# A change to a kernel

A Trainium2 kernel in Tile for eight cores. Each change is traced through the code before it is run; then its result is given, and at the end why.

## The inputs

From the reference program:

~~~python
kernel_name = 'mk_flamingo_gated_d1_seqx_r8_996d9e'
~~~

The reference program's inputs, by name, type and shape, before any split over the cores:

~~~text
x: bfloat16 [64, 128, 128]
ctx_768: bfloat16 [64, 120, 96]
g_xattn: bfloat16 [1]
g_ffn: bfloat16 [1]
L0_xattn_Wq: bfloat16 [128, 128]
L0_xattn_bq: bfloat16 [128]
L0_xattn_Wk: bfloat16 [96, 128]
L0_xattn_bk: bfloat16 [128]
L0_xattn_Wv: bfloat16 [96, 128]
L0_xattn_bv: bfloat16 [128]
L0_xattn_Wo: bfloat16 [128, 128]
L0_xattn_bo: bfloat16 [128]
L0_ffn_n1_w: bfloat16 [128]
L0_ffn_n2_w: bfloat16 [128]
L0_ffn_wq: bfloat16 [128, 128]
L0_ffn_wk: bfloat16 [128, 128]
L0_ffn_wv: bfloat16 [128, 128]
L0_ffn_wo: bfloat16 [128, 128]
L0_ffn_qn_w: bfloat16 [8]
L0_ffn_kn_w: bfloat16 [8]
L0_ffn_gate_w: bfloat16 [4, 128]
L0_ffn_e0_up: bfloat16 [256, 128]
L0_ffn_e0_down: bfloat16 [128, 256]
L0_ffn_e1_w1: bfloat16 [256, 128]
L0_ffn_e1_w2: bfloat16 [256, 128]
L0_ffn_e1_down: bfloat16 [128, 256]
L0_ffn_e2_l1: bfloat16 [256, 128]
L0_ffn_e2_l2: bfloat16 [256, 256]
L0_ffn_e2_l3: bfloat16 [256, 256]
L0_ffn_e2_l4: bfloat16 [128, 256]
L0_ffn_e3_down: bfloat16 [128, 128]
L0_ffn_e3_up: bfloat16 [256, 128]
L0_ffn_e3_out: bfloat16 [128, 256]
~~~

## The kernel

This version passes the check below.

~~~python
import numpy as np
import ml_dtypes
import concourse.tile as tile
from concourse import bass, mybir
AF = mybir.ActivationFunctionType
ALU = mybir.AluOpType
AX = mybir.AxisListType
BF = mybir.dt.bfloat16
F32 = mybir.dt.float32
FH = mybir.dt.float16
CORES = ("core_a", "core_b", "hbm")
NB = 8
GB = 2
NG = NB // GB
T = 128
C = 128
SK = 120
CC = 96
H = 16
HD = 8
SCALE = HD ** -0.5
LN_EPS = 1e-5
RMS_EPS = 1.1920929e-07
BIG = 1e30
HUGE = 3.3895313892515355e38
def input_shard_spec():
    return {"x": (CORES, None, None), "ctx_768": (CORES, None, None)}
def const_tables():
    p = np.arange(128)
    eye = np.eye(128)
    e16 = (p[:, None] // 8 == np.arange(16)[None, :]).astype(np.float64)
    selw = np.zeros((128, 240))
    selw[:, 112:128] = e16
    selT = np.zeros((128, 8, 128))
    for b in range(8):
        selT[16 * b + p // 8, b, p] = 1.0
    cm = np.zeros((128, 4, 64))
    q = np.arange(64)
    cm[0:64] = (p[0:64, None] <= q[None, :])[:, None]
    on1 = np.zeros((128, 56))
    on1[:, 24:32] = 1.0
    on2 = np.zeros((128, 48))
    on2[0:64, 16:24] = 1.0
    on2[64:128, 24:32] = 1.0
    bf = lambda a: a.reshape(128, -1).astype(ml_dtypes.bfloat16)
    mask = (((p // 8) % 4)[:, None] == np.arange(4)[None, :]).astype(np.float32)
    rep = np.zeros((128, 128))
    rep[p % 8, p] = 1.0
    return {
        "f32": np.concatenate([mask, np.full((128, 4), -0.5, np.float32), np.full((128, 16), -1.0, np.float32)], axis=1),
        "fp16": eye.astype(np.float16),
        "eye": np.concatenate([bf(eye), bf(on1)], axis=1),
        "late": np.concatenate([bf(selw), bf(cm), bf(rep), bf(on2)], axis=1),
        "selT": bf(selT),
    }
def kernel(tc, ins, outs):
    nc = tc.nc
    out = outs[0]
    W = {k[3:]: v for k, v in ins.items() if k.startswith("L0_")}
    with (
        tc.sbuf_pool(name="const", bufs=1) as cst,
        tc.sbuf_pool(name="work", bufs=4) as wk,
        tc.sbuf_pool(name="prob", bufs=6) as pp,
        tc.psum_pool(name="pv", bufs=1) as ppv,
        tc.psum_pool(name="mm", bufs=3) as pmm,
    ):
        tab = {k: (nc.inline_tensor(v, name="tab_" + k), v.shape) for k, v in const_tables().items()}
        xs = cst.tile([T, NB, C], BF, name="xs")
        ys = cst.tile([SK, NB, CC], BF, name="ys")
        def load(eng, name, src, shape, dt):
            t = cst.tile(shape, dt, name=name)
            eng.dma_start(out=t[:], in_=src)
            return t
        def ctab(eng, k, dt):
            return load(eng, "k_" + k, tab[k][0][:, :], list(tab[k][1]), dt)
        def xload(g, eng):
            s = slice(g * GB, (g + 1) * GB)
            eng.dma_start(out=xs[:, s, :], in_=ins["x"][s].rearrange("b t c -> t b c"))
        def yload(g, eng):
            s = slice(g * GB, (g + 1) * GB)
            eng.dma_start(out=ys[:, s, :], in_=ins["ctx_768"][s].rearrange("b t c -> t b c"))
        def col(name, n=128, eng=None):
            return load(eng or nc.sync, "c_" + name, W[name][:].unsqueeze(1), [n, 1], BF)
        sy, po = nc.sync, nc.gpsimd
        def part(t, src, eng, a, b):
            eng.dma_start(out=t[:, a:b, :], in_=src[a:b].rearrange("b t c -> t b c"))
        x_in, y_in = ins["x"], ins["ctx_768"]
        part(xs, x_in, sy, 0, 2)
        part(ys, y_in, nc.scalar, 0, 2)
        eye = ctab(sy, "eye", BF)
        ident, on1 = eye[:, 0:128], eye[:, 128:184]
        kf = ctab(nc.scalar, "f32", F32)
        mask, pw4, pw1 = kf[:, 0:4], kf[:, 4:8], kf[:, 8:24]
        wx = {}
        for n, r, e in (("Wk", CC, sy), ("Wv", CC, po), ("Wq", C, po)):
            wx[n] = load(e, "x" + n, W["xattn_" + n][:, :], [r, 128], BF)
        identh = ctab(sy, "fp16", FH)
        bk_b = col("xattn_bk")
        bq_b = col("xattn_bq")
        nc.scalar.preload_act_table_set("natural_log_exp_and_others")
        part(xs, x_in, sy, 2, 8)
        part(ys, y_in, sy, 2, 8)
        gts = cst.tile([128, 2], BF, name="gts")
        po.dma_start(out=gts[:, 0:1], in_=ins["g_xattn"][:].partition_broadcast(128))
        po.dma_start(out=gts[:, 1:2], in_=ins["g_ffn"][:].partition_broadcast(128))
        wx["Wo"] = load(sy, "xWo", W["xattn_Wo"][:, :], [C, 128], BF)
        bv_b = col("xattn_bv")
        bo_r = load(sy, "bo_r", W["xattn_bo"][:].unsqueeze(0), [1, 128], BF)
        wn = {}
        def wload(n, rows, cols, eng):
            blk = max(1, rows // 128)
            p = min(rows, 128)
            wn[n] = load(eng, "n_" + n, W["ffn_" + n].rearrange("(k p) c -> p k c", p=p), [p, blk, cols], BF)
        n1_b = col("ffn_n1_w")
        for n in ("wq", "wk", "wv", "wo"):
            wload(n, 128, 128, sy)
        late = ctab(sy, "late", BF)
        selw, cmask, rep, on2 = late[:, 0:240], late[:, 240:496], late[:, 496:624], late[:, 624:672]
        qkn = cst.tile([8, 2], BF, name="qkn")
        for j, n in enumerate(("ffn_qn_w", "ffn_kn_w")):
            sy.dma_start(out=qkn[:, j:j + 1], in_=W[n][:].unsqueeze(1))
        selT_t = ctab(sy, "selT", BF)
        selT = selT_t[:].rearrange("p (b a) -> p b a", b=8)
        n2row = load(sy, "n2row", W["ffn_n2_w"][:].partition_broadcast(128), [128, 128], BF)
        wload("gate_w", 4, 128, sy)
        for n in ("e2_l1", "e3_up", "e0_up", "e1_w1", "e1_w2"):
            wload(n, 256, 128, sy)
        wload("e2_l2", 256, 256, sy)
        wload("e2_l3", 256, 256, sy)
        wload("e3_down", 128, 128, sy)
        for n in ("e0_down", "e1_down", "e2_l4", "e3_out"):
            wload(n, 128, 256, sy)
        warm = cst.tile([128, 512], BF, name="warm")
        nc.vector.memset(warm[:], 0.0)
        ones1 = cst.tile([1, 128], BF, name="ones1")
        nc.vector.memset(ones1[:], 1.0)
        pv2 = ppv.tile([128, 2, 2, T], F32, name="pv")
        def heat(n):
            for _ in range(n):
                nc.tensor.matmul(pv2[:], lhsT=warm[:, 0:128], rhs=warm[:], start=True, stop=True)
        cb = cst.tile([128, 4], F32, name="cb")
        for i, v in enumerate((LN_EPS, 0.0, RMS_EPS)):
            nc.vector.memset(cb[:, i:i + 1], v)
        vx = cst.tile([SK, 24 + NB * H * 32], FH, name="vx")
        vs = cst.tile([128, 24 + NB * H * 32], FH, name="vs")
        vz = cst.tile([128, 16 + NB * 8 * 32], FH, name="vz")
        def zero(t, margin, n, G):
            a = 0 if G == 0 else margin + G * GB * n * 32
            b = margin + (G + 1) * GB * n * 32
            nc.gpsimd.memset(t[:, a:b].bitcast(F32), 0.0)
        def blocks(t, margin, G, n, off, parts=slice(0, 128)):
            a = margin + G * GB * n * 32
            return t[parts, a:a + GB * n * 32].rearrange("p (n e) -> p n e", e=32)[:, :, off:off + 8]
        zero(vx, 24, H, 0)
        def fcol(src, name, parts=128):
            t = cst.tile([parts, 1], F32, name=name)
            nc.gpsimd.tensor_copy(t[:], src)
            return t
        bkc, bqc = fcol(bk_b[:], "bkc"), fcol(bq_b[:], "bqc")
        n1c = fcol(n1_b[:], "n1c")
        for G in range(1, NG):
            zero(vx, 24, H, G)
        for G in range(NG):
            zero(vs, 24, H, G)
            zero(vz, 16, 8, G)
        tg = cst.tile([128, 2], F32, name="tg")
        wT = {}
        wo_s = wx["Wo"]
        brow = cst.tile([1, 2, 128], BF, name="brow")
        wqk = cst.tile([128, 1], F32, name="wqk")
        yT = cst.tile([CC, NB, SK], BF, name="yT")
        kTx = cst.tile([128, NB, SK], FH, name="kTx")
        x1 = cst.tile([T, NB, C], F32, name="x1")
        mvx = cst.tile([T, NB, 2], F32, name="mvx")
        rsx = cst.tile([T, NB], F32, name="rsx")
        def grp(G):
            return slice(G * GB, (G + 1) * GB)
        def trans(dst, src, kparts):
            idn = identh if src.dtype == FH else ident
            nc.tensor.transpose(dst, src, idn[0:kparts, 0:kparts])
        def heads8(ap):
            return ap.rearrange("p b (h d) -> p (b h) d", d=8)
        def bn(dst, src):
            st = wk.tile([T, 6], F32, name="st")
            nc.vector.bn_stats(st[:], src)
            nc.vector.bn_aggr(dst, st[:])
        def rsqrt_act(dst, src, bias, scale=1.0):
            nc.scalar.activation(dst, src, AF.Ln, scale=scale, bias=cb[:, bias:bias + 1])
            nc.scalar.activation(dst, dst, AF.Exp, scale=-0.5)
        def masked(src):
            dst = wk.tile([128, GB, 4, T], FH, name="qbd")
            for j in range(4):
                nc.vector.tensor_scalar(dst[:, :, j, :], src, mask[:, j:j + 1], None, op0=ALU.mult)
            return dst
        qx, aTx, sop, aTs, mop = {}, {}, {}, {}, {}
        def x_stats(bs):
            for b in bs:
                bn(mvx[:, b, :], xs[:, b, :])
            yield
            rsqrt_act(rsx[:, bs[0]:bs[-1] + 1], mvx[:, bs[0]:bs[-1] + 1, 1], 0)
            yield
        def cross_pre(G):
            gs, bs = grp(G), range(G * GB, (G + 1) * GB)
            ps = pmm.tile([128, GB, 128], BF, name="mm")
            for i, b in enumerate(bs):
                trans(ps[0:CC, i, 0:SK], ys[:, b, :], SK)
            if G == 0:
                for _ in x_stats([0, 1]):
                    pass
            yield
            nc.vector.tensor_copy(yT[:, gs, :], ps[0:CC, :, 0:SK])
            xn = wk.tile([T, GB, C], FH, name="xn")
            for i, b in enumerate(bs):
                nc.vector.tensor_scalar(xn[:, i, :], xs[:, b, :], mvx[:, b, 0:1], rsx[:, b:b + 1],
                                        op0=ALU.subtract, op1=ALU.mult)
            yield
            ps = pmm.tile([128, GB, 128], FH, name="mm")
            for i in range(GB):
                trans(ps[:, i, :], xn[:, i, :], 128)
            kv = pmm.tile([128, 512], F32, name="mm")
            nc.tensor.matmul(kv[:, 0:GB * SK], lhsT=wx["Wk"][:], rhs=yT[:, gs, :], start=True, stop=True)
            yield
            xnT = wk.tile([C, GB, T], FH, name="xnT")
            nc.vector.tensor_copy(xnT[:], ps[:])
            nc.scalar.activation(kTx[:, gs, :], kv[:, 0:GB * SK].rearrange("p (b k) -> p b k", b=GB),
                                 AF.Identity, bias=bkc[:])
            yield
            ps = pmm.tile([128, GB, 128], F32, name="mm")
            nc.tensor.matmul(ps[:], lhsT=wx["Wq"][:], rhs=xnT[:], start=True, stop=True)
            for i, b in enumerate(bs):
                nc.tensor.matmul(kv[0:SK, 256 + 128 * i:384 + 128 * i], lhsT=yT[:, b, :], rhs=wx["Wv"][:],
                                 start=True, stop=True)
            yield
            qT = wk.tile([128, GB, T], FH, name="qT")
            nc.scalar.activation(qT[:], ps[:], AF.Identity, bias=bqc[:])
            yield
            qx[G] = masked(qT[:])
            nc.vector.tensor_copy(blocks(vx, 24, G, H, 0, slice(0, SK)),
                                  kv[0:SK, 256:512].rearrange("p (h d) -> p h d", d=8))
        def cross_S(G, i, half, s):
            for gi in range(2):
                g = 2 * half + gi
                r = slice(32 * g, 32 * g + 32)
                nc.tensor.matmul(s[0:SK, gi, :], lhsT=kTx[r, G * GB + i, :], rhs=qx[G][r, i, :, :],
                                 start=True, stop=True, tile_position=(32 * g, 0))
        def cross_PV(G, i, pv, sm, P):
            for dst, ones in ((pv, False), (sm, True)):
                for j in range(4):
                    for g in range(4):
                        p = 24 + ((G * GB + i) * H + 4 * g + j) * 32 - 8 * j
                        lhsT = on1[0:SK, 24 - 8 * j:56 - 8 * j] if ones else vx[0:SK, p:p + 32]
                        nc.tensor.matmul(dst[32 * g:32 * g + 32, :], lhsT=lhsT,
                                         rhs=P[g // 2][0:SK, g % 2, j * 128:(j + 1) * 128],
                                         start=(j == 0), stop=(j == 3), tile_position=(0, 32 * g),
                                         skip_group_check=True)
        def self_S(G, i, half, s):
            qbd, kn = sop[G][0:2]
            mm = nc.tensor.matmul
            for gi in range(2):
                g = 2 * half + gi
                r = slice(32 * g, 32 * g + 32)
                mm(s[:, gi, 0:256], lhsT=kn[r, i, :], rhs=qbd[r, i, :, 64:128], start=True, stop=True,
                   tile_position=(32 * g, 0), skip_group_check=True)
            for t in range(2):
                for gi in range(2):
                    g = 2 * half + gi
                    r = slice(32 * g, 32 * g + 32)
                    mm(s[64 * t:64 * t + 64, gi, 256:384], lhsT=kn[r, i, 0:64], rhs=qbd[r, i, t::2, 0:64],
                       start=True, stop=True, tile_position=(32 * g, 64 * t), skip_group_check=True)
        def self_mask(p):
            hi = p[64:128, :, 0:384].rearrange("p g (a q) -> p g a q", q=64)
            nc.gpsimd.affine_select(hi, hi, pattern=[[0, 2], [0, 6], [1, 64]], base=0, channel_multiplier=-1,
                                    compare_op=ALU.is_ge, fill=0.0)
            lo = p[0:64, :, 256:384]
            nc.vector.tensor_tensor(lo, lo, cmask[0:64].rearrange("p (g q) -> p g q", g=2), op=ALU.mult)
        def self_PV(G, i, pv, sm, P):
            b = G * GB + i
            mm = nc.tensor.matmul
            for dst, ones in ((pv, False), (sm, True)):
                for j in range(4):
                    for g in range(4):
                        p = 24 + (b * H + 4 * g + j) * 32 - 8 * j
                        lhsT = on1[:, 24 - 8 * j:56 - 8 * j] if ones else vs[:, p:p + 32]
                        mm(dst[32 * g:32 * g + 32, 64:128], lhsT=lhsT,
                           rhs=P[g // 2][:, g % 2, j * 64:(j + 1) * 64],
                           start=(j == 0), stop=(j == 3), tile_position=(0, 32 * g), skip_group_check=True)
                for c in range(2):
                    for g in range(4):
                        p = 16 + (b * 8 + 2 * g + c) * 32 - 16 * c
                        lhsT = on2[:, 16 - 16 * c:48 - 16 * c] if ones else vz[:, p:p + 32]
                        mm(dst[32 * g:32 * g + 32, 0:64], lhsT=lhsT,
                           rhs=P[g // 2][:, g % 2, 256 + 64 * c:320 + 64 * c],
                           start=(c == 0), stop=(c == 1), tile_position=(0, 32 * g), skip_group_check=True)
        def norm(slot, dst, scale=None):
            rec = wk.tile([128, T], F32, name="rec")
            nc.scalar.activation(rec[:], pv2[:, slot, 1], AF.Ln)
            nc.scalar.activation(rec[:], rec[:], AF.Exp, scale=-1.0)
            yield
            if scale is not None:
                nc.vector.scalar_tensor_tensor(dst, pv2[:, slot, 0], scale, rec[:], op0=ALU.mult, op1=ALU.mult)
            else:
                nc.vector.tensor_tensor(dst, pv2[:, slot, 0], rec[:], op=ALU.mult)
        def wtrans(n, scale=None, zero=False, dt=BF):
            src = wn[n]
            p, blk, cols = src.shape[0], src.shape[1], src.shape[2]
            kb = cols // 128
            t = cst.tile([128, kb, blk * p], dt, name="t_" + n)
            if zero:
                nc.gpsimd.memset(t[:, :, 0:32], 0.0)
            ps = pmm.tile([128, kb, blk * p], BF, name="mm")
            for k in range(kb):
                for b in range(blk):
                    trans(ps[:, k, b * p:(b + 1) * p], src[:, b, k * 128:(k + 1) * 128], p)
            yield
            if scale is not None:
                nc.vector.tensor_scalar(t[:], ps[:], scale, None, op0=ALU.mult)
            elif zero:
                nc.vector.tensor_copy(t[:, :, 32:], ps[:, :, 32:])
            else:
                nc.vector.tensor_copy(t[:], ps[:])
            wT[n] = t
            yield
        def consts():
            tge = cst.tile([128, 2], F32, name="tge")
            nc.scalar.activation(tge[:], gts[:], AF.Exp, scale=2.0)
            yield
            nc.vector.tensor_scalar(tge[:], tge[:], 1.0, None, op0=ALU.add)
            nc.vector.reciprocal(tg[:], tge[:])
            nc.vector.tensor_scalar(tg[:], tg[:], -2.0, 1.0, op0=ALU.mult, op1=ALU.add)
            ps = pmm.tile([128, 512], F32, name="mm")
            nc.tensor.matmul(ps[0:1, 0:128], lhsT=bv_b[:], rhs=wo_s[:], start=True, stop=True)
            yield
            bsum = cst.tile([1, 128], F32, name="bsum")
            nc.vector.tensor_tensor(bsum[:], bo_r[:], ps[0:1, 0:128], op=ALU.add)
            nc.vector.tensor_scalar(bsum[:], bsum[:], tg[0:1, 0:1], None, op0=ALU.mult)
            nc.vector.tensor_copy(brow[:, 0], bsum[:])
            nc.vector.tensor_tensor(brow[:, 1], bsum[:], brow[:, 0], op=ALU.subtract)
            yield
            for n in ("wq", "wk", "wv"):
                yield from wtrans(n, scale=n1c[:], dt=FH)
            yield from wtrans("wo", zero=True)
            ps = pmm.tile([128, 512], F32, name="mm")
            nc.tensor.matmul(ps[:, 0:2], lhsT=rep[0:8, :], rhs=qkn[:], start=True, stop=True)
            yield
            qkw = cst.tile([128, 2], F32, name="qkw")
            nc.vector.tensor_copy(qkw[:], ps[:, 0:2])
            nc.vector.tensor_tensor(wqk[:], qkw[:, 0:1], qkw[:, 1:2], op=ALU.mult)
        def moe_weights():
            for n in ("gate_w", "e2_l1", "e3_down", "e0_up", "e1_w1", "e2_l2", "e3_up", "e1_w2", "e2_l3"):
                yield from wtrans(n)
            for n in ("e0_down", "e1_down", "e3_out", "e2_l4"):
                yield from wtrans(n, zero=True)
        def chain_a(G):
            gs, bs = grp(G), range(G * GB, (G + 1) * GB)
            aT = aTx[G]
            ps = pmm.tile([T, GB, C], F32, name="mm")
            nc.tensor.matmul(ps[:], lhsT=ident, rhs=xs[:, gs, :], start=True, stop=False)
            for k in range(2):
                nc.tensor.matmul(ps[:], lhsT=ones1[:], rhs=brow[:, k].unsqueeze(1).to_broadcast([1, GB, 128]),
                                 start=False, stop=False)
            for i in range(GB):
                nc.tensor.matmul(ps[:, i, :], lhsT=aT[:, i, :], rhs=wo_s[:], start=False, stop=(i == GB - 1))
            yield
            nc.scalar.copy(x1[:, gs, :], ps[:])
            yield
            mv = wk.tile([T, GB, 2], F32, name="mv")
            for i, b in enumerate(bs):
                bn(mv[:, i, :], x1[:, b, :])
            rv = wk.tile([T, 2, GB], F32, name="rv")
            nc.vector.tensor_scalar(rv[:, 0], mv[:, :, 1], LN_EPS, None, op0=ALU.add)
            nc.vector.tensor_scalar(rv[:, 1], mv[:, :, 1], 1.0 + RMS_EPS, RMS_EPS * LN_EPS,
                                    op0=ALU.mult, op1=ALU.add)
            yield
            rsqrt_act(rv[:], rv[:], 1)
            yield
            hh = wk.tile([T, GB, C], FH, name="hh")
            for i, b in enumerate(bs):
                nc.vector.tensor_scalar(hh[:, i, :], x1[:, b, :], mv[:, i, 0:1], rv[:, 1, i:i + 1],
                                        op0=ALU.subtract, op1=ALU.mult)
            z = wk.tile([T, GB, C], F32, name="z")
            for i, b in enumerate(bs):
                nc.gpsimd.tensor_scalar(z[:, i, :], x1[:, b, :], mv[:, i, 0:1], rv[:, 0, i:i + 1],
                                        op0=ALU.subtract, op1=ALU.mult)
            yield
            ps = pmm.tile([128, GB, 128], FH, name="mm")
            for i in range(GB):
                trans(ps[:, i, :], hh[:, i, :], 128)
            yield
            hT = wk.tile([C, GB, T], FH, name="hT")
            nc.vector.tensor_copy(hT[:], ps[:])
            yield
            ps = pmm.tile([128, 2, GB, T], F32, name="mm")
            for a, n in enumerate(("wq", "wk")):
                nc.tensor.matmul(ps[:, a], lhsT=wT[n][:, 0, :], rhs=hT[:], start=True, stop=True)
            yield
            raw = wk.tile([128, 2, GB, T], FH, name="raw")
            nc.scalar.copy(raw[:], ps[:])
            ps = pmm.tile([128, 2, GB, 128], F32, name="mm")
            for i in range(GB):
                nc.tensor.matmul(ps[:, 0, i, :], lhsT=hT[:, i, :], rhs=wT["wv"][:, 0, :], start=True, stop=True)
            for i in range(GB):
                nc.tensor.matmul(ps[64:128, 1, i, :], lhsT=hT[:, i, 0:64], rhs=wT["wv"][:, 0, :],
                                 start=True, stop=True, tile_position=(0, 64))
            yield
            sq = wk.tile([128, 2, GB, T], FH, name="sq")
            nc.vector.tensor_tensor(sq[:], raw[:], raw[:], op=ALU.mult)
            nc.vector.tensor_copy(blocks(vs, 24, G, H, 0), heads8(ps[:, 0]))
            nc.gpsimd.tensor_copy(
                blocks(vz, 16, G, 8, 0, slice(0, 64)),
                blocks(vs, 24, G, H, 0, slice(0, 64)).rearrange("p (c t) d -> p c t d", t=2)[:, :, 0, :])
            nc.vector.tensor_copy(
                blocks(vz, 16, G, 8, 8, slice(64, 128)),
                ps[64:128, 1].rearrange("p b (c t d) -> p (b c) t d", t=2, d=8)[:, :, 1, :])
            yield
            ps = pmm.tile([128, T], F32, name="mm")
            n = 2 * GB
            for k in range(n):
                nc.tensor.matmul(ps[:], lhsT=selw[:, 112 - 16 * k:240 - 16 * k], rhs=sq[:, k // GB, k % GB, :],
                                 start=(k == 0), stop=(k == n - 1))
            yield
            rs = wk.tile([128, T], F32, name="rs")
            nc.scalar.activation(rs[:], ps[:], AF.Ln, scale=1.0 / HD, bias=cb[:, 2:3])
            rsb = wk.tile([128, T], FH, name="rsb")
            nc.scalar.activation(rsb[:], rs[:], AF.Exp, scale=-0.5)
            yield
            ps = pmm.tile([128, 2, GB, T], F32, name="mm")
            for k in range(n):
                nc.tensor.matmul(ps[:, k // GB, k % GB, :], lhsT=selT[:, k, :], rhs=rsb[:], start=True, stop=True)
            yield
            qn = wk.tile([128, GB, T], FH, name="qT")
            nc.vector.tensor_tensor(qn[:], raw[:, 0], ps[:, 0], op=ALU.mult)
            kn = wk.tile([128, GB, T], FH, name="kn")
            nc.vector.scalar_tensor_tensor(kn[:], raw[:, 1], wqk[:, 0:1], ps[:, 1], op0=ALU.mult, op1=ALU.mult)
            yield
            sop[G] = (masked(qn[:]), kn, z)
        def chain_b(G):
            gs, z, aT = grp(G), sop[G][2], aTs[G]
            ps = pmm.tile([T, GB, C], F32, name="mm")
            for i in range(GB):
                nc.tensor.matmul(ps[:, i, :], lhsT=aT[:, i, :], rhs=wT["wo"][:, 0, :], start=True, stop=True)
            yield
            x2 = wk.tile([T, GB, C], F32, name="x2")
            nc.vector.tensor_tensor(x2[:], z[:], ps[:], op=ALU.add)
            mv = wk.tile([T, GB, 2], F32, name="mv2")
            for i in range(GB):
                bn(mv[:, i, :], x2[:, i, :])
            ms = wk.tile([T, GB], F32, name="ms")
            nc.vector.tensor_tensor(ms[:], mv[:, :, 0], mv[:, :, 0], op=ALU.mult)
            nc.vector.tensor_tensor(ms[:], ms[:], mv[:, :, 1], op=ALU.add)
            yield
            r3 = wk.tile([T, GB], F32, name="r3")
            if G < NG - 1:
                rsqrt_act(r3[:], ms[:], 2)
            else:
                nc.gpsimd.tensor_scalar(r3[:], ms[:], RMS_EPS, None, op0=ALU.add)
                nc.gpsimd.tensor_tensor(r3[:], r3[:], pw4[:, 0:GB], op=ALU.pow)
            yield
            xf = wk.tile([T, GB, C], FH, name="xf")
            for i in range(GB):
                nc.vector.scalar_tensor_tensor(xf[:, i, :], x2[:, i, :], r3[:, i:i + 1], n2row[:],
                                               op0=ALU.mult, op1=ALU.mult)
            base = wk.tile([T, GB, C], F32, name="base")
            nc.gpsimd.tensor_scalar(base[:], x2[:], tg[:, 1:2], None, op0=ALU.mult)
            nc.gpsimd.tensor_tensor(base[:], base[:], x1[:, gs, :], op=ALU.add)
            yield
            ps = pmm.tile([128, GB, 128], FH, name="mm")
            for i in range(GB):
                trans(ps[:, i, :], xf[:, i, :], 128)
            yield
            xfT = wk.tile([C, GB, T], FH, name="xfT")
            nc.vector.tensor_copy(xfT[:], ps[:])
            mop[G] = [xfT, base]
            yield
            if G % 2:
                yield from gates(G // 2)
        gw = {}
        def gates(Q):
            gp, n4 = nc.vector, 2 * GB
            ps = pmm.tile([T, n4, 4], F32, name="mm")
            for i in range(n4):
                nc.tensor.matmul(ps[:, i, :], lhsT=mop[2 * Q + i // GB][0][:, i % GB, :],
                                 rhs=wT["gate_w"][:, 0, :], start=True, stop=True)
            yield
            t4 = lambda nm: wk.tile([T, n4, 4], F32, name=nm)
            bc4 = lambda a: a.unsqueeze(2).to_broadcast([T, n4, 4])
            lg = t4("lg")
            gp.tensor_scalar(lg[:], ps[:], -HUGE, HUGE, op0=ALU.max, op1=ALU.min)
            mx = wk.tile([T, n4], F32, name="mx")
            gp.tensor_reduce(mx[:], lg[:], axis=AX.X, op=ALU.max)
            d = t4("gd")
            gp.tensor_tensor(d[:], lg[:], bc4(mx[:]), op=ALU.subtract)
            yield
            e = t4("ge")
            if Q == 0:
                nc.scalar.activation(e[:], d[:], AF.Exp)
            else:
                th = t4("gth")
                nc.scalar.activation(th[:], d[:], AF.Tanh, scale=0.5)
            rk = t4("grk")
            gp.memset(rk[:], 0.0)
            for s in range(1, 4):
                n = 4 - s
                ge = t4("gge")
                gp.tensor_tensor(ge[:, :, 0:n], lg[:, :, 0:n], lg[:, :, s:4], op=ALU.is_ge)
                gp.tensor_tensor(rk[:, :, s:4], rk[:, :, s:4], ge[:, :, 0:n], op=ALU.add)
                gp.scalar_tensor_tensor(rk[:, :, 0:n], rk[:, :, 0:n], 1.0, ge[:, :, 0:n],
                                        op0=ALU.add, op1=ALU.subtract)
            yield
            if Q == 1:
                den = t4("gden")
                gp.tensor_scalar(den[:], th[:], -1.0, 1.0, op0=ALU.mult, op1=ALU.add)
                gp.reciprocal(den[:], den[:])
                gp.scalar_tensor_tensor(e[:], th[:], 1.0, den[:], op0=ALU.add, op1=ALU.mult)
            sel = t4("gsel")
            gp.scalar_tensor_tensor(sel[:], rk[:], 1.5, e[:], op0=ALU.is_lt, op1=ALU.mult)
            den2 = t4("gden2")
            gp.scalar_tensor_tensor(den2[:], e[:], 1e-8, sel[:], op0=ALU.mult, op1=ALU.add)
            sm = wk.tile([T, n4], F32, name="gsm")
            gp.tensor_reduce(sm[:], den2[:], axis=AX.X, op=ALU.add)
            gp.reciprocal(sm[:], sm[:])
            gp.tensor_scalar(sm[:], sm[:], tg[:, 1:2], None, op0=ALU.mult)
            w = t4("gw")
            gp.tensor_tensor(w[:], sel[:], bc4(sm[:]), op=ALU.mult)
            gw[Q] = w
        active = []
        class Job:
            def __init__(self, gen, then=None):
                self.gen, self.then, self.done = gen, then, False
            def step(self):
                if self.done:
                    return False
                try:
                    next(self.gen)
                except StopIteration:
                    self.done = True
                    if self.then:
                        self.then()
                return True
            def finish(self):
                n = 0
                while self.step():
                    n += 1
                if n:
                    print("FORCED", n, self.gen.__name__)
        def start(gen, then=None):
            j = Job(gen, then)
            active.append(j)
            return j
        def advance():
            for j in list(active):
                j.step()
                if j.done:
                    active.remove(j)
        pre, ca = {}, {}
        units = [(k, G, i, h) for k in "cs" for G in range(NG) for i in range(GB) for h in range(2)]
        nu = len(units)
        s_t, p_t, pv_t = {}, {}, {}
        def emit_S(u):
            k, G, i, h = units[u]
            (pre if k == "c" else ca)[G].finish()
            s_t[u] = psc.tile([128, 2, 512], F32, name="sc")
            (cross_S if k == "c" else self_S)(G, i, h, s_t[u])
        def emit_exp(u):
            k, G, i, h = units[u]
            p = pp.tile([128, 2, 512], BF, name="p")
            parts, width = (SK, 512) if k == "c" else (128, 384)
            nc.scalar.activation(p[0:parts, :, 0:width], s_t.pop(u)[0:parts, :, 0:width], AF.Exp, scale=SCALE)
            if k == "s":
                self_mask(p)
            p_t[u] = p
        def emit_PV(u):
            k, G, i, h = units[u]
            (cross_PV if k == "c" else self_PV)(G, i, pv2[:, i, 0], pv2[:, i, 1], [p_t.pop(u - 1), p_t.pop(u)])
            if i == 0:
                (aTx if k == "c" else aTs)[G] = wk.tile([C, GB, T], FH, name="aT" + k)
            dst = (aTx if k == "c" else aTs)[G][:, i, :]
            def then():
                if k == "c":
                    ca[G] = start(chain_a(G))
                else:
                    start(chain_b(G))
            start(norm(i, dst, tg[:, 0:1] if k == "c" else None), then if i == GB - 1 else None)
        res = [cst.tile([T, GB, C], BF, name=f"res{G}") for G in range(NG)]
        every = [cst.tile([T, 8, GB * C], BF, name=f"every{G}") for G in range(NG)]
        outv = out.rearrange("(r g b) t c -> g b t r c", g=NG, b=GB)
        def exchange(G):
            with tc.collective(replica_groups=[list(range(8))], shared_outs=[every[G][:]], sems=1) as cc:
                (recv,) = cc.sems
                inc = cc.remote_dma_broadcast_einops(every[G][:], res[G][:].rearrange("p b c -> p (b c)"),
                                                     remote_sem=recv, repeat="R p f -> S p R f")
                cc.wait_inc(recv, inc, acquire=[every[G][:]])
            ev = every[G][:].rearrange("p r (b c) -> b p r c", b=GB)
            for b in range(GB):
                nc.sync.dma_start(out=outv[G, b], in_=ev[b])
        N = GB * T
        blk = lambda t: [t[:, k, :] for k in range(t.shape[1])]
        def ups(wn_, rhs_blocks, nblk):
            ps = pmo.tile([128, 2, N], F32, name="up")
            for o in range(nblk):
                for k, r in enumerate(rhs_blocks):
                    nc.tensor.matmul(ps[:, o, :], lhsT=wT[wn_][:, k, o * 128:(o + 1) * 128], rhs=r,
                                     start=(k == 0), stop=(k == len(rhs_blocks) - 1))
            return ps
        def down(G, e, hid, dn, last=False):
            ps = pmm.tile([T, GB, C], F32, name="mm")
            for i in range(GB):
                for k in range(2):
                    nc.tensor.matmul(ps[:, i, :], lhsT=hid[:, k, i * T:(i + 1) * T], rhs=wT[dn][:, k, :],
                                     start=(k == 0), stop=(k == 1))
            yield
            base, w = mop[G][1], gw[G // 2]
            for i in range(GB):
                acc = base[:, i, :]
                nc.vector.scalar_tensor_tensor(res[G][:, i, :] if last else acc, ps[:, i, :],
                                               w[:, (G % 2) * GB + i, e:e + 1], acc, op0=ALU.mult, op1=ALU.add)
            if last:
                exchange(G)
        def moe_units(G):
            st = {}
            def xr():
                mop_ready(G)
                return [mop[G][0][:].rearrange("p b t -> p (b t)")]
            def unit(nm, wname, src, nblk, after=None):
                def pe():
                    st["ps" + nm] = ups(wname, xr() if src is None else blk(st[src]), nblk)
                def act():
                    t = wk.tile([128, nblk, N], BF, name=nm)
                    nc.scalar.activation(t[:], st["ps" + nm][:, 0:nblk, :], AF.Gelu)
                    st[nm] = t
                    if after:
                        start(after())
                return pe, act
            def pe_g():
                st["w1"] = ups("e1_w1", xr(), 2)
                st["w2"] = ups("e1_w2", xr(), 2)
            def act_g():
                t1 = wk.tile([128, 2, N], BF, name="t1")
                nc.scalar.activation(t1[:], st["w1"][:], AF.Tanh, scale=0.5)
                def rest():
                    u1 = wk.tile([128, 2, N], BF, name="u1")
                    nc.vector.scalar_tensor_tensor(u1[:], t1[:], 1.0, st["w1"][:], op0=ALU.add, op1=ALU.mult)
                    h1 = wk.tile([128, 2, N], BF, name="h1")
                    nc.vector.scalar_tensor_tensor(h1[:], u1[:], 0.5, st["w2"][:], op0=ALU.mult, op1=ALU.mult)
                    yield
                    yield from down(G, 1, h1, "e1_down")
                start(rest())
            return [
                unit("a2", "e2_l1", None, 2),
                unit("a3", "e3_down", None, 1),
                unit("h0", "e0_up", None, 2, lambda: down(G, 0, st["h0"], "e0_down")),
                (pe_g, act_g),
                unit("b2", "e2_l2", "a2", 2),
                unit("h3", "e3_up", "a3", 2, lambda: down(G, 3, st["h3"], "e3_out")),
                unit("h2", "e2_l3", "b2", 2, lambda: down(G, 2, st["h2"], "e2_l4", last=True)),
            ]
        def mop_ready(G):
            while G not in mop:
                assert active
                advance()
        ET = mybir.EngineType
        with tc.manual_schedule(engines={ET.PE, ET.Activation, ET.DVE}):
            with tc.psum_pool(name="sc", bufs=2) as psc:
                pre[0] = Job(cross_pre(0))
                heat(7)
                for n in (3, 2, 2, 3, 3, 2):
                    pre[0].step()
                    heat(n)
                pre[0].finish()
                emit_S(0)
                start(x_stats(list(range(2, NB))))
                start(consts())
                for u in range(nu):
                    k, G, i, h = units[u]
                    if k == "c" and i == 0 and h == 0 and G + 1 < NG:
                        pre[G + 1] = start(cross_pre(G + 1))
                    if u == 0:
                        emit_exp(0)
                        advance()
                    if u == nu // 2:
                        start(moe_weights())
                    if u + 1 < nu:
                        emit_S(u + 1)
                    if u > 0:
                        emit_exp(u)
                        advance()
                    for v in range(max(0, u - 2), u + 1):
                        if v in p_t and units[v][3] == 1 and u - v >= (1 if units[v][0] == "c" else 2):
                            emit_PV(v)
                    advance()
                for v in sorted(p_t):
                    if units[v][3] == 1:
                        emit_PV(v)
            with tc.psum_pool(name="up", bufs=4, reuse_waits="tile") as pmo:
                mu = [un for G in range(NG) for un in moe_units(G)]
                for n in range(len(mu) + 1):
                    if n < len(mu):
                        mu[n][0]()
                    if n >= 1:
                        mu[n - 1][1]()
                    advance()
                while active:
                    advance()
~~~

## The check

Each version is built for the chip and then run in the instruction-level simulator with its race detector on. The run must end, and the outputs must be finite and agree with the reference within bounds. A version can fail by a data race, a semaphore race, a deadlock, NaN or inf, wrong values, a read of memory that it has not written, or a refusal by the build. The simulator fills memory that was never written with NaN and refuses most reads of bytes that still belong to an earlier tile. Tile gives a tile its slot at its first write; tiles of one tag take their slots in the order in which the code first writes them, while other ready work may be reordered; a deadlock over slots is found when the kernel is built. The race detector takes semaphore waits and drains, with what follows from them, as order. Queue order serves between TensorE's matmuls and transposes, except in the row-tile case below; on another engine it does not order a compute instruction's write after an earlier compute instruction's read, whatever the distance. It also counts as data races, when nothing orders them, two engines on one PSUM bank and 32-partition quadrant, reads included; two matmuls from different row tiles of one tiling mode into one bank and quadrant; and two Pool instructions in which different Q7 cores both read or both write the same 16 partitions, the cores being counted from each operand's start partition. A wait on an engine's compute instruction covers its earlier compute instructions. Most reads of SBUF or PSUM bytes last written under another tensor's name are refused, padding included.

## Change 1, to the kernel above

~~~diff
--- before.py
+++ after.py
@@ -213,30 +213,30 @@
             for i, b in enumerate(bs):
                 nc.vector.tensor_scalar(xn[:, i, :], xs[:, b, :], mvx[:, b, 0:1], rsx[:, b:b + 1],
                                         op0=ALU.subtract, op1=ALU.mult)
-            yield
+            yield 1
             ps = pmm.tile([128, GB, 128], FH, name="mm")
             for i in range(GB):
                 trans(ps[:, i, :], xn[:, i, :], 128)
+            yield 1
+            xnT = wk.tile([C, GB, T], FH, name="xnT")
+            nc.vector.tensor_copy(xnT[:], ps[:])
             kv = pmm.tile([128, 512], F32, name="mm")
             nc.tensor.matmul(kv[:, 0:GB * SK], lhsT=wx["Wk"][:], rhs=yT[:, gs, :], start=True, stop=True)
-            yield
-            xnT = wk.tile([C, GB, T], FH, name="xnT")
-            nc.vector.tensor_copy(xnT[:], ps[:])
-            nc.scalar.activation(kTx[:, gs, :], kv[:, 0:GB * SK].rearrange("p (b k) -> p b k", b=GB),
-                                 AF.Identity, bias=bkc[:])
-            yield
-            ps = pmm.tile([128, GB, 128], F32, name="mm")
-            nc.tensor.matmul(ps[:], lhsT=wx["Wq"][:], rhs=xnT[:], start=True, stop=True)
             for i, b in enumerate(bs):
                 nc.tensor.matmul(kv[0:SK, 256 + 128 * i:384 + 128 * i], lhsT=yT[:, b, :], rhs=wx["Wv"][:],
                                  start=True, stop=True)
+            yield 1
+            nc.scalar.activation(kTx[:, gs, :], kv[:, 0:GB * SK].rearrange("p (b k) -> p b k", b=GB),
+                                 AF.Identity, bias=bkc[:])
+            nc.vector.tensor_copy(blocks(vx, 24, G, H, 0, slice(0, SK)),
+                                  kv[0:SK, 256:512].rearrange("p (h d) -> p h d", d=8))
+            ps = pmm.tile([128, GB, 128], F32, name="mm")
+            nc.tensor.matmul(ps[:], lhsT=wx["Wq"][:], rhs=xnT[:], start=True, stop=True)
             yield
             qT = wk.tile([128, GB, T], FH, name="qT")
             nc.scalar.activation(qT[:], ps[:], AF.Identity, bias=bqc[:])
             yield
             qx[G] = masked(qT[:])
-            nc.vector.tensor_copy(blocks(vx, 24, G, H, 0, slice(0, SK)),
-                                  kv[0:SK, 256:512].rearrange("p (h d) -> p h d", d=8))
         def cross_S(G, i, half, s):
             for gi in range(2):
                 g = 2 * half + gi
@@ -319,11 +319,11 @@
             else:
                 nc.vector.tensor_copy(t[:], ps[:])
             wT[n] = t
-            yield
+            yield 1
         def consts():
             tge = cst.tile([128, 2], F32, name="tge")
             nc.scalar.activation(tge[:], gts[:], AF.Exp, scale=2.0)
-            yield
+            yield 1
             nc.vector.tensor_scalar(tge[:], tge[:], 1.0, None, op0=ALU.add)
             nc.vector.reciprocal(tg[:], tge[:])
             nc.vector.tensor_scalar(tg[:], tg[:], -2.0, 1.0, op0=ALU.mult, op1=ALU.add)
@@ -335,7 +335,7 @@
             nc.vector.tensor_scalar(bsum[:], bsum[:], tg[0:1, 0:1], None, op0=ALU.mult)
             nc.vector.tensor_copy(brow[:, 0], bsum[:])
             nc.vector.tensor_tensor(brow[:, 1], bsum[:], brow[:, 0], op=ALU.subtract)
-            yield
+            yield 1
             for n in ("wq", "wk", "wv"):
                 yield from wtrans(n, scale=n1c[:], dt=FH)
             yield from wtrans("wo", zero=True)
@@ -345,11 +345,9 @@
             qkw = cst.tile([128, 2], F32, name="qkw")
             nc.vector.tensor_copy(qkw[:], ps[:, 0:2])
             nc.vector.tensor_tensor(wqk[:], qkw[:, 0:1], qkw[:, 1:2], op=ALU.mult)
-        def moe_weights():
-            for n in ("gate_w", "e2_l1", "e3_down", "e0_up", "e1_w1", "e2_l2", "e3_up", "e1_w2", "e2_l3"):
-                yield from wtrans(n)
-            for n in ("e0_down", "e1_down", "e3_out", "e2_l4"):
-                yield from wtrans(n, zero=True)
+        def moe_weights(names):
+            for n in names:
+                yield from wtrans(n, zero=n in ("e0_down", "e1_down", "e3_out", "e2_l4"))
         def chain_a(G):
             gs, bs = grp(G), range(G * GB, (G + 1) * GB)
             aT = aTx[G]
@@ -381,18 +379,18 @@
             for i, b in enumerate(bs):
                 nc.gpsimd.tensor_scalar(z[:, i, :], x1[:, b, :], mv[:, i, 0:1], rv[:, 0, i:i + 1],
                                         op0=ALU.subtract, op1=ALU.mult)
-            yield
+            yield 1
             ps = pmm.tile([128, GB, 128], FH, name="mm")
             for i in range(GB):
                 trans(ps[:, i, :], hh[:, i, :], 128)
             yield
             hT = wk.tile([C, GB, T], FH, name="hT")
             nc.vector.tensor_copy(hT[:], ps[:])
-            yield
+            yield 1
             ps = pmm.tile([128, 2, GB, T], F32, name="mm")
             for a, n in enumerate(("wq", "wk")):
                 nc.tensor.matmul(ps[:, a], lhsT=wT[n][:, 0, :], rhs=hT[:], start=True, stop=True)
-            yield
+            yield 1
             raw = wk.tile([128, 2, GB, T], FH, name="raw")
             nc.scalar.copy(raw[:], ps[:])
             ps = pmm.tile([128, 2, GB, 128], F32, name="mm")
@@ -422,7 +420,7 @@
             nc.scalar.activation(rs[:], ps[:], AF.Ln, scale=1.0 / HD, bias=cb[:, 2:3])
             rsb = wk.tile([128, T], FH, name="rsb")
             nc.scalar.activation(rsb[:], rs[:], AF.Exp, scale=-0.5)
-            yield
+            yield 1
             ps = pmm.tile([128, 2, GB, T], F32, name="mm")
             for k in range(n):
                 nc.tensor.matmul(ps[:, k // GB, k % GB, :], lhsT=selT[:, k, :], rhs=rsb[:], start=True, stop=True)
@@ -462,7 +460,7 @@
             base = wk.tile([T, GB, C], F32, name="base")
             nc.gpsimd.tensor_scalar(base[:], x2[:], tg[:, 1:2], None, op0=ALU.mult)
             nc.gpsimd.tensor_tensor(base[:], base[:], x1[:, gs, :], op=ALU.add)
-            yield
+            yield 1
             ps = pmm.tile([128, GB, 128], FH, name="mm")
             for i in range(GB):
                 trans(ps[:, i, :], xf[:, i, :], 128)
@@ -470,8 +468,8 @@
             xfT = wk.tile([C, GB, T], FH, name="xfT")
             nc.vector.tensor_copy(xfT[:], ps[:])
             mop[G] = [xfT, base]
-            yield
             if G % 2:
+                yield 1
                 yield from gates(G // 2)
         gw = {}
         def gates(Q):
@@ -524,30 +522,34 @@
             gw[Q] = w
         active = []
         class Job:
-            def __init__(self, gen, then=None):
-                self.gen, self.then, self.done = gen, then, False
+            def __init__(self, gen, then=None, fast=False, need=1):
+                self.gen, self.then, self.done, self.fast = gen, then, False, fast
+                self.need, self.held = need, 0
             def step(self):
-                if self.done:
-                    return False
+                if self.done or self.need and sum(j.held for j in active if j is not self) >= 3:
+                    return
                 try:
-                    next(self.gen)
+                    self.held, self.need = self.need, None
+                    self.need = next(self.gen) or 0
                 except StopIteration:
-                    self.done = True
+                    self.done, self.held = True, 0
                     if self.then:
                         self.then()
-                return True
             def finish(self):
                 n = 0
-                while self.step():
+                while not self.done:
+                    advance()
                     n += 1
                 if n:
                     print("FORCED", n, self.gen.__name__)
-        def start(gen, then=None):
-            j = Job(gen, then)
+        def start(gen, then=None, fast=False, need=1):
+            j = Job(gen, then, fast, need)
             active.append(j)
             return j
-        def advance():
+        def advance(fast_only=False):
             for j in list(active):
+                if fast_only and not j.fast:
+                    continue
                 j.step()
                 if j.done:
                     active.remove(j)
@@ -565,8 +567,6 @@
             p = pp.tile([128, 2, 512], BF, name="p")
             parts, width = (SK, 512) if k == "c" else (128, 384)
             nc.scalar.activation(p[0:parts, :, 0:width], s_t.pop(u)[0:parts, :, 0:width], AF.Exp, scale=SCALE)
-            if k == "s":
-                self_mask(p)
             p_t[u] = p
         def emit_PV(u):
             k, G, i, h = units[u]
@@ -576,10 +576,10 @@
             dst = (aTx if k == "c" else aTs)[G][:, i, :]
             def then():
                 if k == "c":
-                    ca[G] = start(chain_a(G))
+                    ca[G] = start(chain_a(G), fast=G >= 2)
                 else:
-                    start(chain_b(G))
-            start(norm(i, dst, tg[:, 0:1] if k == "c" else None), then if i == GB - 1 else None)
+                    start(chain_b(G), fast=G == NG - 1)
+            start(norm(i, dst, tg[:, 0:1] if k == "c" else None), then if i == GB - 1 else None, fast=True, need=0)
         res = [cst.tile([T, GB, C], BF, name=f"res{G}") for G in range(NG)]
         every = [cst.tile([T, 8, GB * C], BF, name=f"every{G}") for G in range(NG)]
         outv = out.rearrange("(r g b) t c -> g b t r c", g=NG, b=GB)
@@ -641,15 +641,15 @@
                     nc.vector.scalar_tensor_tensor(u1[:], t1[:], 1.0, st["w1"][:], op0=ALU.add, op1=ALU.mult)
                     h1 = wk.tile([128, 2, N], BF, name="h1")
                     nc.vector.scalar_tensor_tensor(h1[:], u1[:], 0.5, st["w2"][:], op0=ALU.mult, op1=ALU.mult)
-                    yield
+                    yield 1
                     yield from down(G, 1, h1, "e1_down")
-                start(rest())
+                start(rest(), need=0)
             return [
                 unit("a2", "e2_l1", None, 2),
                 unit("a3", "e3_down", None, 1),
                 unit("h0", "e0_up", None, 2, lambda: down(G, 0, st["h0"], "e0_down")),
+                unit("b2", "e2_l2", "a2", 2),
                 (pe_g, act_g),
-                unit("b2", "e2_l2", "a2", 2),
                 unit("h3", "e3_up", "a3", 2, lambda: down(G, 3, st["h3"], "e3_out")),
                 unit("h2", "e2_l3", "b2", 2, lambda: down(G, 2, st["h2"], "e2_l4", last=True)),
             ]
@@ -660,43 +660,48 @@
         ET = mybir.EngineType
         with tc.manual_schedule(engines={ET.PE, ET.Activation, ET.DVE}):
             with tc.psum_pool(name="sc", bufs=2) as psc:
-                pre[0] = Job(cross_pre(0))
+                pre[0] = start(cross_pre(0))
                 heat(7)
                 for n in (3, 2, 2, 3, 3, 2):
                     pre[0].step()
                     heat(n)
                 pre[0].finish()
                 emit_S(0)
-                start(x_stats(list(range(2, NB))))
-                start(consts())
+                start(x_stats(list(range(2, NB))), need=0, fast=True)
+                start(consts(), need=0)
                 for u in range(nu):
                     k, G, i, h = units[u]
                     if k == "c" and i == 0 and h == 0 and G + 1 < NG:
-                        pre[G + 1] = start(cross_pre(G + 1))
+                        pre[G + 1] = start(cross_pre(G + 1), fast=True)
+                    if u == 8:
+                        start(moe_weights(("gate_w", "e2_l1", "e3_down", "e2_l2", "e1_w1", "e2_l3")))
+                    if u == 12:
+                        start(moe_weights(("e0_up", "e3_up", "e1_w2", "e0_down", "e3_out", "e1_down", "e2_l4")))
+                    if u > 0 and u + 1 < nu:
+                        emit_S(u + 1)
+                    emit_exp(u)
+                    if u and units[u - 1][0] == "s":
+                        self_mask(p_t[u - 1])
+                    advance()
                     if u == 0:
-                        emit_exp(0)
+                        emit_S(1)
+                    for v in list(p_t):
+                        if units[v][3] == 1 and u - v == (1 if units[v][0] == "c" else 2):
+                            emit_PV(v)
+                    advance(fast_only=True)
+                self_mask(p_t[nu - 1])
+                for v in sorted(p_t):
+                    if v in p_t and units[v][3] == 1:
                         advance()
-                    if u == nu // 2:
-                        start(moe_weights())
-                    if u + 1 < nu:
-                        emit_S(u + 1)
-                    if u > 0:
-                        emit_exp(u)
-                        advance()
-                    for v in range(max(0, u - 2), u + 1):
-                        if v in p_t and units[v][3] == 1 and u - v >= (1 if units[v][0] == "c" else 2):
-                            emit_PV(v)
-                    advance()
-                for v in sorted(p_t):
-                    if units[v][3] == 1:
                         emit_PV(v)
             with tc.psum_pool(name="up", bufs=4, reuse_waits="tile") as pmo:
                 mu = [un for G in range(NG) for un in moe_units(G)]
-                for n in range(len(mu) + 1):
-                    if n < len(mu):
-                        mu[n][0]()
-                    if n >= 1:
-                        mu[n - 1][1]()
+                mu[0][0]()
+                mu[1][0]()
+                for n in range(len(mu)):
+                    mu[n][1]()
+                    if n + 2 < len(mu):
+                        mu[n + 2][0]()
                     advance()
                 while active:
                     advance()
~~~

### Trace

1. Hunks in order.
 - `cross_pre`: `kv` ("mm" PSUM tag) is allocated one segment later. Both of its readers move into the following segment, before the `Wq` tile.
 - Various `yield` become `yield 1` in `wtrans`, `consts`, `chain_a`, `chain_b` and `rest`.
 - `moe_weights` takes names.
 - `Job` gains `need`, `held` and `fast`; `finish` now calls `advance()`; `advance` gains `fast_only`.
 - `self_mask` leaves `emit_exp` and runs one unit later.
 - `moe_units` places "b2" before `pe_g`.
 - The main loop and the `mu` pipeline are reordered ("sc" 2 slots, "up" 4 slots).

2. `cross_pre`. Segment 2 transposes into `ps`. Segment 3 copies `xnT` from it, allocates `kv`, and writes columns 0:240 and 256:512. Segment 4 reads both ranges, then allocates the `Wq` tile. Every reader comes before the next allocation of its job, so one live tile replaces two. ScalarE and VectorE both read the bank of `kv`. They are separate engines on one bank, but within one tile Tile orders such a pair. Each matmul into `kv` is a closed `start=True, stop=True` group, so a cleared bit costs nothing. `vx` blocks are zeroed by `zero(vx, 24, H, G)` in earlier code, and the dependency is tracked.

3. `pre[0]`: seven `next` calls end the generator. The loop makes six; `finish` calls `advance()` once, and it ends. It is in `active` through `start`, so `finish` can reach it.

4. Can `finish` spin for ever? A step is refused only when the others hold 3 or more. A grant needs others at 2 or fewer, so total `held` never exceeds 3. A holder then sees at most 2 and always moves. No spin.

5. Does every "mm" allocation follow a `need` of 1?
 - `cross_pre` segments 0, 2, 3 and 4, `consts` and `wtrans`, `chain_b`, `gates`, and `down` (default 1, or after `yield 1` in `rest`) all do.
 - In `chain_a`, the `ps = pmm.tile([128, T], F32, name="mm")` for `selw` follows an unaltered plain `yield`. It is uncounted, so a fourth live tile is possible against `bufs=3`.

6. Does a fourth tile close a cycle? TensorE would wait at the `selw` matmul until another job's reader on ScalarE or VectorE runs.
 - That reader is emitted no later than the holder's next step. Within consecutive passes, jobs ahead of it read only tiles filled before `selw`.
 - A cycle needs something on that engine that depends on later TensorE work. The `Ln` of `norm` after an `emit_PV` would be such an instruction. The next step finds when `selw` is issued.

7. Hand run of `chain_a`.
 - G=0: `emit_PV(3)` at u=4, `norm` ends at u=5, and segments run from u=6; raw and V are at u=14. `emit_S(16)` at u=15 then forces six passes: sq, selw, rs, selT, qn, masked. No PV falls among them.
 - G=1: starts at u=9 and reaches hh at u=14. Its selw is forced pass 6; the next pass comes after `emit_exp(15)`, whose S is older.
 - G=2 (fast): about u=15, fast pass. `emit_exp(16)` reads S(16), already issued; no PV falls between.
 - G=3: starts at u=17 and reaches selw in the fast pass of u=22. `emit_exp(23)` reads S(23), issued at the top of u=22; the next PV is at u=23 after the main pass. Other holders then are about the second weight job and `chain_b(0)`, so the three slots suffice.
 
 The uncounted allocation does not close a cycle on these trips.

8. Names read before creation. `consts` starts with `need=0`: `tg` is written at u=1 and `brow` at u=2. wq is stored at u=4, wk at 6, wv at 8, wo at 10, and `wqk` at 12. First uses: `norm` at u=3, `chain_a(0)` at u=6, wq and wk at u=13, wv at u=14, `wqk` in forced pass 5. `x_stats` for blocks 2 to 7 precedes `pre[1]` in `active`, and its second segment runs in the same fast pass just before `xn`. All in time.

9. PV and masks. At u, `self_mask(p_t[u - 1])` precedes the PV of v=u-2. v=17: tiles 16 and 17 are masked at u=17 and 18, PV at 19. v=31: tile 30 is masked at u=31, tile 31 by the line after the loop, then `emit_PV(31)`. "p" peaks near 4 of 6. The `pv2` slot of v=1 is read by u=3 and rewritten at u=6. The slot of v=27 is written at u=29 and read through u=30, before the final PV.

10. "sc": `emit_S(u + 1)` takes the slot of unit u-1, whose exp was emitted one trip before. At u=0, S(1) takes the second slot. "qbd": `sop[3]` reuses the slot of `qx[3]`, whose last matmul S(15) is issued at u=14.

11. `mu` pipeline for G=0. "b2" (index 3) is issued at n=1 after the `a2` activation at n=0. "h3" (5) at n=3 follows `a3` at n=1; "h2" (6) at n=4 follows `b2` at n=3. "up" slots at n=4: w1, w2, h3 and h2, exactly 4. The `advance` then emits the reads of w1 and w2 in `rest` before another allocation at n=5. This closes.

12. `gw[0]`: `chain_b(1)` starts at u=26, segments run u=27 to 31, and `mop[1]` is set in the pass before `emit_PV(31)`. `gates(0)` takes n=0 to 3. The "h0" `down` starts at n=2 and reads `gw[0]` at n=3, later in the list than `chain_b(1)`. This fits by one list position. A refusal would delay it, but the other holders, the weight job among them, are fewer than three.

13. Accumulation into `base`: e1 and e3 are read at n=6, and `last=True` at n=7 follows them. Weight jobs start at u=8 and u=12. Their 12 and 14 steps, helped by forced passes, end before `mu`; `gate_w` is first.

14. Weighing: the riskiest places are the uncounted `selw` tile and the tight `gw[0]` read. The first is closed by no PV falling between `selw` and the pending readers where slots are full. The second is closed by list order. No new access lacks a tracked dependency. The forecast is a pass, with a slot deadlock as the remaining risk.

Verdict before the run: it passes the check (chance of passing: 77 in 100).

### Result

The version passed the check.

## Why change 1 passed

A near version deadlocked:

~~~text
concourse.bass_interp.DeadlockException: Deadlock detected!
Tile mm_1070 (needed by I-1071, InstMatmult from kernel.py::416) is waiting for a slot of tag 'mm' (without tag= or offset=, a tile's tag is its name) of pool 'mm' (bufs=3); all of that tag's slots are held by mm_1027, mm_1041, mm_1050.
If the tiles on a line above must be live at the same time, raise bufs= for their tag or give some of them another tag.
Core 0, ins I-1072, InstMatmult from kernel.py::416 deadlocked waiting for instruction I-1071, InstMatmult from kernel.py::416 to start in instruction I-1072
[cut]
~~~

From that version to this one (the hunks that bear on the fault; 6 others are left out):

~~~diff
--- before.py
+++ after.py
@@ -214,21 +214,23 @@
                 nc.vector.tensor_scalar(xn[:, i, :], xs[:, b, :], mvx[:, b, 0:1], rsx[:, b:b + 1],
                                         op0=ALU.subtract, op1=ALU.mult)
-            yield
+            yield 1
             ps = pmm.tile([128, GB, 128], FH, name="mm")
             for i in range(GB):
                 trans(ps[:, i, :], xn[:, i, :], 128)
+            yield 1
+            xnT = wk.tile([C, GB, T], FH, name="xnT")
+            nc.vector.tensor_copy(xnT[:], ps[:])
             kv = pmm.tile([128, 512], F32, name="mm")
             nc.tensor.matmul(kv[:, 0:GB * SK], lhsT=wx["Wk"][:], rhs=yT[:, gs, :], start=True, stop=True)
-            yield
-            xnT = wk.tile([C, GB, T], FH, name="xnT")
-            nc.vector.tensor_copy(xnT[:], ps[:])
-            nc.scalar.activation(kTx[:, gs, :], kv[:, 0:GB * SK].rearrange("p (b k) -> p b k", b=GB),
-                                 AF.Identity, bias=bkc[:])
-            yield
-            ps = pmm.tile([128, GB, 128], F32, name="mm")
-            nc.tensor.matmul(ps[:], lhsT=wx["Wq"][:], rhs=xnT[:], start=True, stop=True)
             for i, b in enumerate(bs):
                 nc.tensor.matmul(kv[0:SK, 256 + 128 * i:384 + 128 * i], lhsT=yT[:, b, :], rhs=wx["Wv"][:],
                                  start=True, stop=True)
+            yield 1
+            nc.scalar.activation(kTx[:, gs, :], kv[:, 0:GB * SK].rearrange("p (b k) -> p b k", b=GB),
+                                 AF.Identity, bias=bkc[:])
+            nc.vector.tensor_copy(blocks(vx, 24, G, H, 0, slice(0, SK)),
+                                  kv[0:SK, 256:512].rearrange("p (h d) -> p h d", d=8))
+            ps = pmm.tile([128, GB, 128], F32, name="mm")
+            nc.tensor.matmul(ps[:], lhsT=wx["Wq"][:], rhs=xnT[:], start=True, stop=True)
             yield
             qT = wk.tile([128, GB, T], FH, name="qT")
@@ -320,9 +320,9 @@
                 nc.vector.tensor_copy(t[:], ps[:])
             wT[n] = t
-            yield
+            yield 1
         def consts():
             tge = cst.tile([128, 2], F32, name="tge")
             nc.scalar.activation(tge[:], gts[:], AF.Exp, scale=2.0)
-            yield
+            yield 1
             nc.vector.tensor_scalar(tge[:], tge[:], 1.0, None, op0=ALU.add)
             nc.vector.reciprocal(tg[:], tge[:])
@@ -336,5 +336,5 @@
             nc.vector.tensor_copy(brow[:, 0], bsum[:])
             nc.vector.tensor_tensor(brow[:, 1], bsum[:], brow[:, 0], op=ALU.subtract)
-            yield
+            yield 1
             for n in ("wq", "wk", "wv"):
                 yield from wtrans(n, scale=n1c[:], dt=FH)
@@ -380,5 +380,5 @@
                 nc.gpsimd.tensor_scalar(z[:, i, :], x1[:, b, :], mv[:, i, 0:1], rv[:, 0, i:i + 1],
                                         op0=ALU.subtract, op1=ALU.mult)
-            yield
+            yield 1
             ps = pmm.tile([128, GB, 128], FH, name="mm")
             for i in range(GB):
@@ -387,9 +387,9 @@
             hT = wk.tile([C, GB, T], FH, name="hT")
             nc.vector.tensor_copy(hT[:], ps[:])
-            yield
+            yield 1
             ps = pmm.tile([128, 2, GB, T], F32, name="mm")
             for a, n in enumerate(("wq", "wk")):
                 nc.tensor.matmul(ps[:, a], lhsT=wT[n][:, 0, :], rhs=hT[:], start=True, stop=True)
-            yield
+            yield 1
             raw = wk.tile([128, 2, GB, T], FH, name="raw")
             nc.scalar.copy(raw[:], ps[:])
@@ -421,5 +421,5 @@
             rsb = wk.tile([128, T], FH, name="rsb")
             nc.scalar.activation(rsb[:], rs[:], AF.Exp, scale=-0.5)
-            yield
+            yield 1
             ps = pmm.tile([128, 2, GB, T], F32, name="mm")
             for k in range(n):
@@ -523,24 +523,26 @@
         active = []
         class Job:
-            def __init__(self, gen, then=None, fast=False):
+            def __init__(self, gen, then=None, fast=False, need=1):
                 self.gen, self.then, self.done, self.fast = gen, then, False, fast
+                self.need, self.held = need, 0
             def step(self):
-                if self.done:
-                    return False
+                if self.done or self.need and sum(j.held for j in active if j is not self) >= 3:
+                    return
                 try:
-                    next(self.gen)
+                    self.held, self.need = self.need, None
+                    self.need = next(self.gen) or 0
                 except StopIteration:
-                    self.done = True
+                    self.done, self.held = True, 0
                     if self.then:
                         self.then()
-                return True
             def finish(self):
                 n = 0
-                while self.step():
+                while not self.done:
+                    advance()
                     n += 1
                 if n:
                     print("FORCED", n, self.gen.__name__)
-        def start(gen, then=None, fast=False):
-            j = Job(gen, then, fast)
+        def start(gen, then=None, fast=False, need=1):
+            j = Job(gen, then, fast, need)
             active.append(j)
             return j
@@ -659,5 +661,5 @@
         with tc.manual_schedule(engines={ET.PE, ET.Activation, ET.DVE}):
             with tc.psum_pool(name="sc", bufs=2) as psc:
-                pre[0] = Job(cross_pre(0))
+                pre[0] = start(cross_pre(0))
                 heat(7)
                 for n in (3, 2, 2, 3, 3, 2):
~~~

The tightest place is the PSUM tag "mm", three slots. Counting back from the last hunk header that shows `rsb`, the near version's `kernel.py::416` is the `selw` matmul in `chain_a`. Its tile mm_1070 waited for a slot while mm_1027, mm_1041 and mm_1050 held all three.

In the near version a job took a new tile whatever the others held, and `finish` ran `while self.step()`: one job alone, the others' readers not emitted. With PE, Activation and DVE manually scheduled, PE stops at `selw`. Likely a reader that would free a slot sits in a later step, or behind work that needs PE. The message names neither the holders' jobs nor their readers.

This version refuses a step that declares a tile when `sum(j.held for j in active if j is not self) >= 3`. Its `finish` calls `advance()`, so every active job is offered a step, and `pre[0]` is put in `active` so that this reaches it.

The `selw` tile itself still follows a plain `yield` and is uncounted. Its safety thus comes from the schedule that the gate leaves elsewhere, not from the gate on that line. The rule, that a tile waits while its tag's slots are all held, comes from the message; the gate comes from the code.

On a chip. No chip run of this version is shown, and a pass in the simulator leaves that open.

The trace in hindsight. Steps 4 and 5 decided it: the gate bounds counted tiles at three, and `selw` is the one uncounted allocation, the very line in the near message.

Step 7 is false at "Other holders then are about the second weight job and `chain_b(0)`". PV(19) is emitted at u=21, its `norm` ends at u=22, and `chain_b(0)`, not fast, takes its first tile at u=23, after `selw` of G=3.

Several of the times in steps 7 and 8 are false as well. `cross_pre` takes seven steps and gets only six before `emit_S` calls its `finish`, so a pass of all jobs is forced at u=3, 7 and 11, which the trace leaves out. Step 7 also assumes that no gated step is refused, yet the first step of `chain_a(1)` is refused at u=10, when `chain_a(0)`, `pre[3]` and the first weight job hold one tile each.

Counted by hand with both, `selw` is issued at u=14, 16, 16 and 21 for G=0 to 3, and `wq`, `wk`, `wv`, `wo` and `wqk` are written at u=3, 5, 7, 8 and 10. The order that step 8 needs still holds. At each `selw` at most two other "mm" tiles still wait for their readers to be emitted, so it is never a fourth; that, and not the absence of a PV as step 14 says, is what keeps it safe. Both weight jobs have ended by u=21, so step 12 is also wrong to count one as a holder. The pass settles the doubts of steps 6 and 12 for this schedule. The trace did not credit `finish` calling `advance()` as a guard against a deadlock; the repair changes it together with the gate, so the run does not tell the two apart.

To carry over. When generator jobs share a PSUM tag under a manual engine order, check at each segment that allocates whether the gate counts it, and whether a forced finish also emits the other jobs' readers.
